# A change to a kernel

A Trainium2 kernel in raw Bass. Each change is traced through the code before it is run; then its result is given, and at the end why.

## The inputs

From the reference program:

~~~python
kernel_name = 'mk_gnn_resnorm_d2_gnn_r32_6c0a6a'
~~~

The reference program's inputs, by name, type and shape:

~~~text
x: float32 [3125, 128]
src: int32 [50000]
dst: int32 [50000]
edge_weight: float32 [50000]
L0_gnn_W_msg: float32 [128, 128]
L0_gnn_b_msg: float32 [128]
L0_gnn_W_ih: float32 [384, 128]
L0_gnn_W_hh: float32 [384, 128]
L0_gnn_b_ih: float32 [384]
L0_gnn_b_hh: float32 [384]
L1_gnn_We0: float32 [256, 128]
L1_gnn_be0: float32 [128]
L1_gnn_Wn0: float32 [256, 128]
L1_gnn_bn0: float32 [128]
L1_gnn_We1: float32 [384, 128]
L1_gnn_be1: float32 [128]
L1_gnn_Wn1: float32 [256, 128]
L1_gnn_bn1: float32 [128]
L1_gnn_We2: float32 [384, 128]
L1_gnn_be2: float32 [128]
L1_gnn_Wn2: float32 [256, 128]
L1_gnn_bn2: float32 [128]
~~~

## The kernel

This version passes the check below. Parts that the changes do not touch are left out, as marked.

~~~python
from contextlib import ExitStack
import concourse.bass as bass
from concourse import mybir
F32 = mybir.dt.float32
BF16 = mybir.dt.bfloat16
F16 = mybir.dt.float16
I32 = mybir.dt.int32
U8 = mybir.dt.uint8
U32 = mybir.dt.uint32
ALU = mybir.AluOpType
ACT = mybir.ActivationFunctionType
AXIS_X = mybir.AxisListType.X
P = 128
NODES = 3125
EDGES = 50000
D = 128
GRU_STEPS = 5
EPS = 1e-5
WINDOWS = -(-NODES // P)
PADDED = WINDOWS * P
LAST = NODES - (WINDOWS - 1) * P
TILES = -(-EDGES // P)
TCH = 4
SPANS = 8
SPAN = -(-NODES // SPANS)
SPAN_COLS = -(-SPAN // 4) * 4
BAND = P // SPANS
BANDS = -(-NODES // BAND)
BAND_STEPS = EDGES // P + BANDS
HOT_BATCH = 8
BAND_ROOM = -(-BAND_STEPS // HOT_BATCH) * HOT_BATCH
SPAN_MUL, SPAN_SHIFT = 1341, 19
QUAD = 4
QUADS = -(-(EDGES // P + WINDOWS) // QUAD)
STEPS = QUADS * QUAD
SORT_STEPS = 128
SORT_QUADS = 43
SORT_TILES = SORT_QUADS * QUAD
REST_STEPS = STEPS - SORT_STEPS
REST_QUADS = REST_STEPS // QUAD
SLOTS = SORT_QUADS + REST_QUADS
TRIPLES = REST_QUADS // 2
EXTRA_EVERY = TRIPLES // (SORT_QUADS - TRIPLES)
ALL_TILES = 759
ROW_SLOTS = 4
RECORD = 5
HOT_CHUNKS = (0, 8, 24, 48, REST_QUADS)
CHUNK = 512
CHUNKS = -(-NODES // CHUNK)
NO_NODE = 4095
class Marks:
    def __init__(self, sem, base=0):
        self.sem, self.base, self.n = sem, base, 0
    def on(self, ins):
        self.n += 1
        ins.then_inc(self.sem, 1)
        return self.base + self.n
def build(nc, x, xT, src, dst, edge_weight, W_msgT, b_msg, W_ihT, W_hhT, b_ih, b_hh,
          We0, be0, Wn0, bn0, We1, be1, Wn1, bn1, We2, be2, Wn2, bn2, out, debug=None):
    ctx = ExitStack()
    with ctx:
        psum = ctx.enter_context(nc.psum_tensor("psum", [P, 8, CHUNK], F32))
        def sb(name, shape, dt):
            return ctx.enter_context(nc.sbuf_tensor(name, shape, dt))
        keep = {
            "ident": sb("ident", [P, P], F32),
            "ones": sb("ones", [P, P], F32),
            "lane_f": sb("lane_f", [P, 1], F32),
            "col_f": sb("col_f", [P, P], F32),
            "list_i": sb("list_i", [1, SORT_QUADS, 4 * QUAD], I32),
# ... lines 71 to 75 left out
        keep["placed"] = ctx.enter_context(nc.semaphore("placed"))
        keep["sorted_got"] = ctx.enter_context(nc.semaphore("sorted_got"))
        hT = sb("hT", [P, PADDED], F32)
        dst_rows = nc.dram_tensor("dst_rows", (STEPS * P,), BF16, kind="Internal").ap()
        records = nc.dram_tensor("records", ((ALL_TILES + SORT_STEPS) * P, RECORD), F32, kind="Internal").ap()
        keep["records"] = records
        tables = [nc.dram_tensor(f"{name}_table", (P, STEPS), dt, kind="Internal").ap()
                  for name, dt in (("src", I32), ("dst", F32), ("weight", F32))]
        with ExitStack() as l0:
            def l0_sb(name, shape, dt):
                return l0.enter_context(nc.sbuf_tensor(name, shape, dt))
# ... lines 87 to 109 left out
        keep["hot_all"] = sb("hot_all", [P, REST_STEPS * P], BF16)
        keep["hot_in"] = [ctx.enter_context(nc.semaphore(f"hot_in{i}")) for i in range(len(HOT_CHUNKS) - 1)]
        keep["w_ab"] = sb("w_ab", [P, 2 * D], F32)
        keep["b_rep_e"] = sb("b_rep_e", [P, D], F32)
        keep["first_in"] = ctx.enter_context(nc.semaphore("first_in"))
# ... lines 115 to 120 left out
def clear_semaphores(nc):
    used = sorted(int(n) for n in nc.released_uncleared_semaphores)
    with nc.Block() as block:
        @block.sync
        def _(sp):
            start = 0
            for i in range(1, len(used) + 1):
                if i == len(used) or used[i] != used[i - 1] + 1:
                    sp.sem_clear(range(used[start], used[i - 1] + 1))
                    start = i
def step_tables(nc, src, dst, edge_weight, l0_inputs, psum, keep, hT, params, dst_rows, tables):
    xT, W_msgT, b_msg, W_ihT, W_hhT, b_ih, b_hh = l0_inputs
    with ExitStack() as ctx:
        def sb(name, shape, dt):
            return ctx.enter_context(nc.sbuf_tensor(name, shape, dt))
        def sem(name):
            return ctx.enter_context(nc.semaphore(name))
        W = WINDOWS
# ... lines 139 to 149 left out
        HALF = BANDS // 2
        OTHERS = W - 1
# ... lines 152 to 170 left out
        S, T = SORT_STEPS, SORT_TILES
# ... lines 172 to 198 left out
        SORT_BANK, CHAINED = 7, 4
# ... lines 200 to 220 left out
        def _(pool):
# ... lines 222 to 233 left out
            nc.gpsimd.memset(keep["record_of"][:], 0.0).then_inc(pad_on, 1)
        def over_banks(bank, n):
            return psum[:, bank:bank + 2, :].rearrange("p b c -> p (b c)")[:, 0:n]
        def sort_on_dve(dve, v, after):
# ... lines 238 to 315 left out
            def after(ins):
                dve.wait_ge(vec, v.on(ins))
# ... lines 318 to 320 left out
            v.on(nc.vector.tensor_copy(keep["lane_f"][:], lane_i[:]))
# ... lines 322 to 325 left out
                v.on(nc.vector.tensor_scalar(lane_q[:, q:q + 1], keep["lane_f"][:], float(q * P), None,
                                             ALU.add))
# ... lines 328 to 408 left out
        def _(pe):
            ones = keep["ones"]
            def over_tiles(out, lhsT, rhs):
                for q in range(TCH):
                    mm = nc.tensor.matmul(out, lhsT(q), rhs(q), start=(q == 0), stop=(q == TCH - 1))
                return mm
# ... lines 415 to 463 left out
            def below(i):
                a = i * CHAINED
                n = min(CHAINED, W - a)
                return a, n, psum[:, i, 0:n * S]
# ... lines 468 to 482 left out
            nc.tensor.matmul(psum[0:W, SORT_BANK, 192:192 + S], first_place[0:W, :], win_steps[0:W, :],
                             start=False, stop=True).then_inc(bases, 1)
            pe.wait_ge(vec, done["step_base"])
            for i in range(chains):
# ... lines 487 to 498 left out
        def _(sp):
            sp.wait_ge(padded, 3)
            for n, dram in (("dst", dst), ("src", src), ("weight", edge_weight)):
                full = dram[0:q_full * P * P].rearrange("(q r p) -> r q p", p=P, r=P)
                sp.dma_start(raw[n][:, 0:q_full, :], full).then_inc(edges_in[n], 16)
                part = dram[q_full * P * P:whole * P].rearrange("(r p) -> r p", p=P)
                sp.dma_start(raw[n][0:q_rows, q_full, :], part).then_inc(edges_in[n], 16)
                tail = dram[whole * P:EDGES].rearrange("(r p) -> r p", r=1)
                sp.dma_start(raw[n][q_rows:q_rows + 1, q_full, 0:rest], tail).then_inc(edges_in[n], 16)
# ... lines 508 to 530 left out
def build_adjacency(nc, psum, keep, adj):
    with ExitStack() as ctx:
        def sb(name, shape, dt):
            return ctx.enter_context(nc.sbuf_tensor(name, shape, dt))
        def sem(name):
            return ctx.enter_context(nc.semaphore(name))
        MOVES, BATCHES, STAGES, BANKS, AT_ONCE, PE_AT_ONCE = 12, 3, 6, 8, 28, 28
        span_h, key_h, place_f = keep["span_h"], keep["key_h"], keep["place_f"]
        src_hot = sb("src_hot", [P, MOVES, SPAN_COLS], F16)
        dst_hot = sb("dst_hot", [P, BATCHES, HOT_BATCH, P], F16)
# ... lines 541 to 551 left out
        def _(pool):
            nc.gpsimd.memset(zeros[:], 0.0).then_inc(zeroed, 1)
            pool.wait_ge(zeroed, 1)
            last = (BANDS - 1) % SPANS * BAND + BAND
            nc.gpsimd.memset(adj[last:P, WINDOWS - 1, :], 0.0).then_inc(zeroed, 1)
            for s in range(SORT_STEPS):
                if s:
                    pool.wait_ge(counted, s * (BAND_STEPS // SORT_STEPS))
                nc.gpsimd.indirect_dma_start(
                    out=keep["records"],
                    out_offset=bass.IndirectOffsetOnAxis(ap=keep["place_i"][:, s:s + 1].bitcast(U32), axis=0),
                    in_=keep["record_of"][:, s, :], in_offset=None).then_inc(keep["placed"], 16)
        @block.vector
        def _(dve):
            for s in range(BAND_STEPS):
                if s % HOT_BATCH == 0:
# ... lines 568 to 570 left out
                    nc.vector.tensor_tensor(
                        dst_hot[:, b % BATCHES, :, :],
                        span_h[:, 0:P].unsqueeze(1).broadcast_to([P, HOT_BATCH, P]),
                        key_h[:, s:s + HOT_BATCH].unsqueeze(2).broadcast_to([P, HOT_BATCH, P]),
                        ALU.is_equal).then_inc(dst_on, 1)
                if s >= MOVES:
                    dve.wait_ge(counted, s - MOVES + 1)
                nc.vector.tensor_scalar(src_hot[:, s % MOVES, :], span_h, place_f[:, s:s + 1], None,
                                        ALU.is_equal).then_inc(src_on, 1)
        @block.tensor
        def _(pe):
# ... lines 582 to 633 left out
def chunk_width(c):
    return min(CHUNK, NODES - c * CHUNK)
def group_tiles(g):
    return range(4 * g, min(4 * g + 4, WINDOWS))
def gated_steps(nc, psum, keep, hT, params, adj):
    with ExitStack() as ctx:
        def sb(name, shape, dt):
            return ctx.enter_context(nc.sbuf_tensor(name, shape, dt))
        def sem(name):
            return ctx.enter_context(nc.semaphore(name))
# ... lines 644 to 658 left out
        high = sem("high")
# ... lines 660 to 669 left out
        M_BANKS, AGG_BANK = (0, 1, 2), 3
        R_BANK, Z_BANK, IN_BANK, HN_BANK = 4, 5, 6, 7
        AHEAD = len(M_BANKS)
        EARLY = 5
        EXPONENT, TOP, TWICE = 0x7F800000, float((127 + 127 + 14) << 23), float((127 + 127) << 23)
# ... lines 675 to 677 left out
        def _(dve):
            m = Marks(setup)
            def after(ins):
                dve.wait_ge(setup, m.on(ins))
# ... lines 682 to 701 left out
            def scale(s, g):
                k = len(group_tiles(g))
                dve.wait_ge(messages, s * CHUNKS + g + 1)
                nc.vector.scalar_tensor_tensor(
                    out=scaled_m[:, g % 2, 0:k * P].rearrange("p (t d) -> p t d", d=P),
                    in0=psum[:, M_BANKS[g % AHEAD], 0:k * P].rearrange("p (t d) -> p t d", d=P),
                    scalar=scales[:, 0:1], in1=b_rep[:].unsqueeze(1).broadcast_to([P, k, D]),
                    op0=ALU.mult, op1=ALU.add).then_inc(scaled, 1)
            def split(s, g):
                k = len(group_tiles(g))
                dve.wait_ge(high, s * CHUNKS + g + 1)
                nc.vector.tensor_tensor(parts[:, 4 * g:4 * g + k, 1, :],
                                        scaled_m[:, g % 2, 0:k * P].rearrange("p (t d) -> p t d", d=P),
                                        parts[:, 4 * g:4 * g + k, 0, :], ALU.subtract).then_inc(low, 1)
            def split_groups(s, groups):
                if groups[0] or not isinstance(s, int):
                    dve.wait_ge(low, s * CHUNKS + groups[0])
                scale(s, groups[0])
                for g in groups[1:]:
                    if g >= 2:
                        dve.wait_ge(low, s * CHUNKS + g - 1)
                    scale(s, g)
                    split(s, g - 1)
                split(s, groups[-1])
# ... lines 726 to 746 left out
            def step(s, last):
                first = s * CHUNKS
                split_groups(s, range(EARLY, CHUNKS))
                with dve.Fori(0, CHUNKS - 2) as c:
                    gate(first + c + 1, bass.ds(c * CHUNK, CHUNK), CHUNK)
                if not last:
                    split_groups(s + 1, range(AHEAD))
                c = CHUNKS - 1
                gate(first + c, slice((c - 1) * CHUNK, c * CHUNK), CHUNK)
                if not last:
                    split_groups(s + 1, range(AHEAD, EARLY))
                gate(first + c + 1, slice(c * CHUNK, NODES), chunk_width(c))
# ... lines 759 to 763 left out
        def _(pe):
            def make_messages(s, g):
                pe.wait_ge(h_new, s * CHUNKS + g + 1)
                if g >= AHEAD:
                    pe.wait_ge(scaled, s * CHUNKS + g - AHEAD + 1)
                for i, t in enumerate(group_tiles(g)):
                    mm = nc.tensor.matmul(psum[:, M_BANKS[g % AHEAD], i * P:(i + 1) * P],
                                          hT[:, t * P:(t + 1) * P], w_msg[:], start=True, stop=True)
                mm.then_inc(messages, 1)
            def sum_over(cols, n_cols, windows):
                for w in windows:
                    for part in range(2):
                        mm = nc.tensor.matmul(psum[:, AGG_BANK, 0:n_cols], parts[:, w, part, :],
                                              adj[:, w, cols], start=(w == 0 and part == 0),
                                              stop=(w == WINDOWS - 1 and part == 1))
                return mm
            def sum_chunk(at, cols, n_cols):
                pe.wait_ge(agg_out, at - 1)
                sum_over(cols, n_cols, range(WINDOWS)).then_inc(summed, 1)
            def gate_products(at, slot, cols, n_cols):
                pe.wait_ge(h_new, at + CHUNKS - 1)
                for bank, g, alone in ((R_BANK, 0, False), (Z_BANK, 1, False), (HN_BANK, 2, True)):
                    nc.tensor.matmul(psum[:, bank, 0:n_cols], w_hh[:, g * D:(g + 1) * D], hT[:, cols],
                                     start=True, stop=alone)
                pe.wait_ge(agg_out, at)
                for bank, g, alone in ((R_BANK, 0, False), (Z_BANK, 1, False), (IN_BANK, 2, True)):
                    mm = nc.tensor.matmul(psum[:, bank, 0:n_cols], w_ih[:, g * D:(g + 1) * D],
                                          agg[:, slot, 0:n_cols], start=alone, stop=True)
                mm.then_inc(gates, 1)
# ... lines 793 to 796 left out
            def sum_groups(s, groups, to_make):
                for g in groups:
                    pe.wait_ge(low, s * CHUNKS + g + 1)
                    mm = sum_over(slice(0, CHUNK), CHUNK, group_tiles(g))
                    if g + AHEAD in to_make:
                        make_messages(s, g + AHEAD)
                return mm
            def start_step(s):
                for g in range(AHEAD):
                    make_messages(s, g)
# ... lines 807 to 829 left out
        def _(act):
            def split(s, g):
                k = len(group_tiles(g))
                act.wait_ge(scaled, s * CHUNKS + g + 1)
                nc.scalar.activation(parts[:, 4 * g:4 * g + k, 0, :],
                                     scaled_m[:, g % 2, 0:k * P].rearrange("p (t d) -> p t d", d=P),
                                     ACT.Copy).then_inc(high, 1)
            def take_sum(at, slot, n_cols):
                act.wait_ge(summed, at)
                nc.scalar.activation(agg[:, slot, 0:n_cols], psum[:, AGG_BANK, 0:n_cols],
                                     ACT.Copy, scale=scales[:, 1:2]).then_inc(agg_out, 1)
            def gate(at, n_cols):
                act.wait_ge(gates, at)
                act.wait_ge(h_new, at + CHUNKS - 1)
                nc.scalar.activation(r[:, 0:n_cols], psum[:, R_BANK, 0:n_cols], ACT.Sigmoid,
                                     bias=b_rz[:, 0:1]).then_inc(r_on, 1)
                nc.scalar.activation(z[:, 0:n_cols], psum[:, Z_BANK, 0:n_cols], ACT.Sigmoid,
                                     bias=b_rz[:, 1:2]).then_inc(z_on, 1)
                act.wait_ge(n_pre, at)
                nc.scalar.activation(n[:, 0:n_cols], n[:, 0:n_cols], ACT.Tanh,
                                     bias=b_i[:, 2:3]).then_inc(n_on, 1)
# ... lines 851 to 877 left out
            step(GRU_STEPS - 1, last=True)
def load_hot(engine, hot_all, hot_in, dst_rows, i):
    a, b = HOT_CHUNKS[i] * QUAD * P, HOT_CHUNKS[i + 1] * QUAD * P
    skip = SORT_STEPS * P
    engine.dma_start(hot_all[:, a:b], dst_rows[skip + a:skip + b].rearrange("(a n) -> a n", a=1)
                     .broadcast_to([P, b - a])).then_inc(hot_in[i], 16)
def add_and_norm(nc, tag, v, base, result, psum, keep, hT, dst_rows=None, first_loads=()):
    with ExitStack() as ctx:
        def sb(name, shape, dt):
            return ctx.enter_context(nc.sbuf_tensor(name + tag, shape, dt))
        def sem(name):
            return ctx.enter_context(nc.semaphore(name + tag))
        BATCHES = (range(0, 1), range(1, 3), range(3, 5), range(5, 7))
# ... lines 891 to 904 left out
        def tiles(batch):
            return range(group_tiles(batch[0])[0], group_tiles(batch[-1])[-1] + 1)
        def parts(dram, batch):
            a, b = tiles(batch)[0], tiles(batch)[-1] + 1
            whole = min(b, full)
            yield v[:, a:whole, :], dram[a * P:whole * P, :].rearrange("(t p) d -> p t d", p=P)
            if b > full:
                yield v[0:LAST, full, :], dram[full * P:NODES, :]
# ... lines 913 to 975 left out
        def _(act):
# ... lines 977 to 984 left out
            if result is None:
                for g in range(CHUNKS):
                    n = chunk_width(g)
                    act.wait_ge(back, g + 1)
                    nc.scalar.activation(hT[:, g * CHUNK:g * CHUNK + n], psum[:, g, 0:n],
                                         ACT.Copy).then_inc(back_out, 1)
def edge_layers(nc, weights, psum, keep, hT, dst_rows, tables, debug):
    with ExitStack() as ctx:
        def sb(name, shape, dt):
            return ctx.enter_context(nc.sbuf_tensor(name, shape, dt))
        t = {
            "q_parts": sb("q_parts", [P, WINDOWS, 3, D], BF16),
            "agg_t": sb("agg_t", [P, PADDED], F32),
            "p_sb": sb("p_sb", [P, WINDOWS, D], F32),
            "dst_loc": sb("dst_loc", [P, REST_STEPS], F32),
            "weight": sb("weight", [P, REST_STEPS], F32),
            "src_i": sb("src_i", [P, REST_STEPS], I32),
        }
        t["rows_in"] = [ctx.enter_context(nc.semaphore(f"rows{j}")) for j in range(ROW_SLOTS)]
        t["over_row_in"] = [ctx.enter_context(nc.semaphore(f"over_row_in{i}")) for i in range(len(weights))]
        t["sorted_rows"] = nc.dram_tensor("sorted_rows", (SORT_TILES, 2, P), U8, kind="Internal").ap()
        t["hot_all"], t["hot_in"] = keep["hot_all"], keep["hot_in"]
        t["w_ab"], t["b_rep_e"] = keep["w_ab"], keep["b_rep_e"]
        for name, shape in (("w_n", [P, 2, D]), ("b_n", [P, 1])):
            t[name] = sb(name, shape, F32)
        p_dram = nc.dram_tensor("p_dram", (NODES, D), F32, kind="Internal").ap()
        e_dram = [nc.dram_tensor(f"e{i}_dram", (SLOTS, P, QUAD * P), F32, kind="Internal").ap()
                  for i in range(2)]
        over_dram = [nc.dram_tensor(f"over{i}_dram", (ALL_TILES - SORT_TILES, P, P), F32, kind="Internal").ap()
# ... lines 1014 to 1025 left out
def weight_loads(t, update, products):
    loads = []
    if update is not None:
        Wn, bn = update
        loads += [(t["w_n"][:], Wn.rearrange("(h p) d -> p h d", p=P)),
                  (t["b_n"][:], bn.rearrange("(p a) -> p a", a=1))]
    if products is not None:
        We, be = products
        loads += [(t["w_ab"][:, 0:D], We[0:D, :]), (t["w_ab"][:, D:2 * D], We[D:2 * D, :]),
                  (t["b_rep_e"][:], be.rearrange("(a n) -> a n", a=1).broadcast_to([P, D]))]
    return loads
def node_stage(nc, tag, update, products, psum, hT, t, p_dram, tables=None, keep=None):
    with ExitStack() as ctx:
        def sb(name, shape, dt):
            return ctx.enter_context(nc.sbuf_tensor(name + tag, shape, dt))
        def sem(name):
            return ctx.enter_context(nc.semaphore(name + tag))
        RESIDUES = 3
        residue = sb("residue_q", [P, RESIDUES, 2, D], F32)
# ... lines 1045 to 1048 left out
        p_out = sem("p_out")
        high, mid = sem("q_high"), sem("q_mid")
        resid, low = sem("q_resid"), sem("q_low")
        stored = sem("p_stored")
        tabs = sem("tabs_in")
        made = sem("made")
        turned = sem("turned_s")
        turned_on = sem("turned_on")
        pairs = [range(a, min(a + 2, WINDOWS)) for a in range(0, WINDOWS, 2)] if products else []
        N = len(pairs)
        q_parts, p_sb = t["q_parts"], t["p_sb"]
        P_BANKS, U_BANKS = 6, 2
        def bank(i, half):
            k = len(pairs[i])
            return psum[:, i % P_BANKS, 0:k * 2 * D].rearrange("p (k h d) -> p k h d", k=k, h=2)[:, :, half, :]
        block = ctx.enter_context(nc.Block())
        @block.sync
        def _(sp):
            if tables is not None:
                for i, to in enumerate((t["src_i"], t["dst_loc"], t["weight"])):
                    sp.dma_start(to[:], tables[i][:, SORT_STEPS:STEPS]).then_inc(tabs, 16)
                sp.wait_ge(turned_on, 2)
# ... lines 1071 to 1073 left out
            if products:
                starts = (0, 4, 7, 10, N - 1)
                for a, b in zip(starts, starts[1:]):
                    sp.wait_ge(p_out, b)
                    sp.dma_start(p_dram[a * 2 * P:b * 2 * P, :].rearrange("(t p) d -> p t d", p=P),
                                 p_sb[:, a * 2:b * 2, :]).then_inc(stored, 16)
                sp.wait_ge(p_out, N)
                sp.dma_start(p_dram[(WINDOWS - 1) * P:NODES, :],
                             p_sb[0:LAST, WINDOWS - 1, :]).then_inc(stored, 16)
                sp.wait_ge(stored, 16 * len(starts))
        @block.gpsimd
        def _(pool):
            if products and not update:
                nc.gpsimd.memset(t["agg_t"][:], 0.0).then_inc(made, 1)
            if products and update:
                pool.wait_ge(updated, CHUNKS)
                nc.gpsimd.memset(t["agg_t"][:], 0.0).then_inc(made, 1)
            if tables is not None:
                pool.wait_ge(tabs, 80)
        @block.tensor
        def _(pe):
            def new_x(c):
                n = chunk_width(c)
                o = psum[:, P_BANKS + c % U_BANKS, 0:n]
                if c >= U_BANKS:
                    pe.wait_ge(x_on, c - U_BANKS + 1)
                nc.tensor.matmul(o, t["w_n"][:, 0, :], hT[:, c * CHUNK:c * CHUNK + n],
                                 start=True, stop=False)
                nc.tensor.matmul(o, t["w_n"][:, 1, :], t["agg_t"][:, c * CHUNK:c * CHUNK + n],
                                 start=False, stop=True).then_inc(updated, 1)
            if tables is not None:
                pe.wait_ge(keep["sorted_got"], 16)
                for b, (a, n) in enumerate(((0, P), (P, SORT_TILES - P))):
                    for f in range(2):
                        mm = nc.tensor.transpose(psum[0:n, P_BANKS + b, f * P:(f + 1) * P],
                                                 keep["sorted_in"][:, a:a + n, f], keep["ident"][:])
                    mm.then_inc(turned, 1)
# ... lines 1111 to 1114 left out
                    new_x(c)
            for i, pair in enumerate(pairs):
                if update:
                    pe.wait_ge(x_on, i // 2 + 1)
                if i >= P_BANKS:
                    pe.wait_ge(p_out, i - P_BANKS + 1)
                    pe.wait_ge(resid, i - P_BANKS + 1)
                for k, w in enumerate(pair):
                    mm = nc.tensor.matmul(psum[:, i % P_BANKS, k * 2 * D:(k + 1) * 2 * D],
                                          hT[:, w * P:(w + 1) * P], t["w_ab"][:], start=True, stop=True)
                mm.then_inc(product, 1)
                if update and i % 2 == 0 and i // 2 + U_BANKS < CHUNKS:
                    new_x(i // 2 + U_BANKS)
        @block.scalar
        def _(act):
            def take_x(c):
                n = chunk_width(c)
                act.wait_ge(updated, c + 1)
                nc.scalar.activation(hT[:, c * CHUNK:c * CHUNK + n], psum[:, P_BANKS + c % U_BANKS, 0:n],
                                     ACT.Relu, bias=t["b_n"][:, 0:1]).then_inc(x_on, 1)
            def second_part(i):
                a, k = pairs[i][0], len(pairs[i])
                act.wait_ge(resid, i + 1)
                nc.scalar.activation(q_parts[:, a:a + k, 1, :], residue[:, i % RESIDUES, 0:k, :],
                                     ACT.Copy).then_inc(mid, 1)
            if update:
                for c in range(CHUNKS if not products else U_BANKS):
                    take_x(c)
            for i, pair in enumerate(pairs):
                a, k = pair[0], len(pair)
                act.wait_ge(product, i + 1)
                nc.scalar.activation(q_parts[:, a:a + k, 0, :], bank(i, 1), ACT.Copy).then_inc(high, 1)
                if update and i % 2 == 0 and i // 2 + U_BANKS < CHUNKS:
                    take_x(i // 2 + U_BANKS)
                if i >= 1:
                    second_part(i - 1)
            if pairs:
                second_part(N - 1)
        @block.vector
        def _(dve):
            def third_part(i):
                a, k = pairs[i][0], len(pairs[i])
                dve.wait_ge(mid, i + 1)
                nc.vector.tensor_tensor(q_parts[:, a:a + k, 2, :], residue[:, i % RESIDUES, 0:k, :],
                                        q_parts[:, a:a + k, 1, :], ALU.subtract).then_inc(low, 1)
            if tables is not None:
                for b, n in enumerate((P, SORT_TILES - P)):
                    dve.wait_ge(turned, b + 1)
                    nc.vector.tensor_scalar(
                        turned_rows[0:n, b, :, :],
                        psum[0:n, P_BANKS + b, 0:2 * P].rearrange("p (f l) -> p f l", f=2), 200.0, None,
                        ALU.min).then_inc(turned_on, 1)
            if tables is not None:
                dve.wait_ge(keep["first_in"], 48)
            for i, pair in enumerate(pairs):
                a, k = pair[0], len(pair)
                dve.wait_ge(high, i + 1)
                if i >= RESIDUES:
                    dve.wait_ge(low, i - RESIDUES + 1)
                nc.vector.tensor_tensor(residue[:, i % RESIDUES, 0:k, :], bank(i, 1), q_parts[:, a:a + k, 0, :],
                                        ALU.subtract).then_inc(resid, 1)
                nc.vector.tensor_tensor(p_sb[:, a:a + k, :], bank(i, 0),
                                        t["b_rep_e"][:].unsqueeze(1).broadcast_to([P, k, D]),
                                        ALU.add).then_inc(p_out, 1)
                if i >= 1:
                    third_part(i - 1)
            if pairs:
                third_part(N - 1)
def edge_pass(nc, tag, nth, Wc, psum, keep, t, is_first, p_dram, e_before, e_after, over_before,
              over_after, next_loads, dst_rows):
    with ExitStack() as ctx:
        def sb(name, shape, dt):
            return ctx.enter_context(nc.sbuf_tensor(name + tag, shape, dt))
        def sem(name):
            return ctx.enter_context(nc.semaphore(name + tag))
        WIDE = QUAD * P
        LAG = 2
        ROWS, BEFORE, AFTER, LOADED, PAIRS, OWN = ROW_SLOTS, 3, 3, 2, 2, 2
        w_c = sb("w_c", [P, D], F32)
        rows = sb("rows", [P, ROWS, WIDE], F32)
        own = sb("own", [P, OWN, WIDE], F32)
        before = sb("before", [P, BEFORE, WIDE], F32)
        after = sb("after", [P, AFTER, WIDE], F32)
        hot_w = sb("hot_w", [P, LAG + 1, QUAD, P], F32)
        pair_rows = sb("pair_rows", [P, LOADED, 2 * WIDE], U8)
        pair_src = sb("pair_src", [P, PAIRS, QUAD, P], F32)
        pair_dst = sb("pair_dst", [P, PAIRS, QUAD, P], BF16)
        hot_all = t["hot_all"]
        over_rec = sb("over_rec", [P, RECORD], F32)
        over_src = sb("over_src", [P, 1], I32)
        over_win = sb("over_win", [1, 1], I32)
        over_row = sb("over_row", [P, D], F32)[:]
        over_hot = sb("over_hot", [P, P], F32)[:]
        over_hot_w = sb("over_hot_w", [P, P], F32)[:]
        over_turned = sb("over_turned", [P, P], BF16)[:]
        over_in = sb("over_in", [P, P], F32)[:]
        over_out = sb("over_out", [P, P], F32)[:]
        w_in = sem("w_in")
        rows_in = t["rows_in"]
        before_in = [sem(f"before{j}") for j in range(BEFORE)]
        stored = [sem(f"stored{j}") for j in range(AFTER)]
        pair_in = [sem(f"pair{j}") for j in range(LOADED)]
        next_in = sem("next_in")
        hot_t_on = sem("hot_t_on")
        pair_on = sem("pair_on")
        spread = sem("spread")
        added = sem("added")
# ... lines 1222 to 1242 left out
        E_BANKS, T_BANKS, A_BANKS = (0, 1, 2), (3, 4), (5, 6, 7)
# ... lines 1244 to 1250 left out
        def sorted_of(q):
            return sorted_slots.index(q) if order[q][0] == "sorted" else None
        def tiles_of(i):
            return order[sorted_slots[i]][1]
        def rest_of(q):
            return order[q][1]
        def slot_of(b):
            return rest_slots[b]
        def lists(i, first, engine):
            end = 4 * QUAD if i < TRIPLES else 2 * QUAD
            _, values = nc.values_load_multi_w_load_instructions(
                keep["list_i"][0:1, i, first:end], engines=(engine,), min_val=0, max_val=WINDOWS - 1,
                skip_runtime_bounds_check_because="a window's number is a count of at most all the windows but one")
            return values
        def overflow(engine):
            return nc.values_load(keep["over_i"][0:1, 0:1], engines=(engine,), min_val=0,
                                  max_val=ALL_TILES - SORT_TILES)
        def over_window(engine):
            return nc.values_load(over_win[0:1, 0:1], engines=(engine,), min_val=0, max_val=WINDOWS - 1)
        def window_at(q):
            return 0 if sorted_of(q) is not None else (rest_of(q) % 2 + 1) * QUAD
        def e_of(q):
            i = sorted_of(q)
            return rows[:, rest_of(q) % ROWS, :] if i is None else own[:, i % OWN, :]
# ... lines 1275 to 1277 left out
            def further_rows():
                with pool.Fori(0, overflow(mybir.EngineType.Pool)) as i:
                    pool.wait_ge(over_hots_on, i * 4 + 4)
                    pool.sem_inc(over_gathering, 1)
                    nc.gpsimd.indirect_dma_start(
                        out=over_row, out_offset=None, in_=p_dram,
                        in_offset=bass.IndirectOffsetOnAxis(ap=over_src[:].bitcast(U32), axis=0),
                    ).then_inc(over_row_in, 16)
# ... lines 1286 to 1301 left out
        def _(sp):
            def load_pair(i):
                sp.dma_start(pair_rows[:, i % LOADED, :],
                             t["sorted_rows"][tiles_of(i) * QUAD:(tiles_of(i) + 1) * QUAD, :, :].rearrange("(a t) f l -> a (t f l)", a=1)
                             .broadcast_to([P, 2 * WIDE])).then_inc(pair_in[i % LOADED], 16)
            def load_before(q):
                sp.dma_start(before[:, q % BEFORE, :], e_before[q]).then_inc(before_in[q % BEFORE], 16)
            def store_after(q):
                sp.wait_ge(after_on, q + 1)
                sp.dma_start(e_after[q], after[:, q % AFTER, :]).then_inc(stored[q % AFTER], 16)
            sp.dma_start(over_rec[:], keep["records"][SORT_TILES * P:(SORT_TILES + 1) * P, :]).then_inc(over_rec_in, 16)
            for i in range(LOADED):
# ... lines 1314 to 1318 left out
            with sp.Fori(0, overflow(mybir.EngineType.SP)) as i:
# ... lines 1320 to 1327 left out
                sp.wait_ge(over_agg_on, i + 1)
                sp.dma_start(over_rec[:], keep["records"][bass.ds(i * P + (SORT_TILES + 1) * P, P), :]
                             ).then_inc(over_rec_in, 16)
                sp.wait_ge(over_rec_in, i * 16 + 32)
                sp.sem_inc(over_kept, 1)
            for to, dram in next_loads:
                sp.dma_start(to, dram).then_inc(next_in, 16)
            for q in range(SLOTS):
                i = sorted_of(q)
                if i is not None and i + LOADED < SORT_QUADS:
                    sp.wait_ge(pair_on, 2 * (i + 1))
                    load_pair(i + LOADED)
                if e_before is not None and q + BEFORE < SLOTS:
                    sp.wait_ge(spread, q + 1)
                    load_before(q + BEFORE)
                if e_after is not None and q >= LAG:
                    store_after(q - LAG)
            if e_after is not None:
# ... lines 1346 to 1348 left out
            if e_after is not None:
                for j in range(AFTER):
                    sp.wait_ge(stored[j], 16 * len(range(j, SLOTS, AFTER)))
        @block.tensor
        def _(pe):
            if e_before is not None:
                pe.wait_ge(w_in, 16)
            def products(q, values):
                i, b = sorted_of(q), rest_of(q)
                if q >= len(E_BANKS) and sorted_of(q - len(E_BANKS)) is not None:
                    pe.wait_ge(e_on, q - len(E_BANKS) + 1)
                elif q >= len(E_BANKS):
                    pe.wait_ge(added, rest_of(q - len(E_BANKS)) + 1)
                if i is not None:
                    pe.wait_ge(pair_on, 2 * (i + 1))
                elif is_first:
                    pe.wait_ge(hot_t_on, b + 1)
                if e_before is not None:
                    pe.wait_ge(before_in[q % BEFORE], 16 * (q // BEFORE + 1))
                for m in range(QUAD):
                    o = psum[:, E_BANKS[q % len(E_BANKS)], m * D:(m + 1) * D]
                    if i is not None:
                        nc.tensor.matmul(o, pair_src[:, i % PAIRS, m, :], t["p_sb"][:, bass.ds(values[m], 1), :],
                                         start=True, stop=False)
                        hot, window = pair_dst[:, i % PAIRS, m, :], values[QUAD + m]
                    else:
                        s = (b * QUAD + m) * P
                        hot, window = hot_all[:, s:s + P], values[(b % 2 + 2) * QUAD + m]
                    for part in range(3):
                        mm = nc.tensor.matmul(o, hot, t["q_parts"][:, bass.ds(window, 1), part, :],
                                              start=(part == 0 and i is None),
                                              stop=(part == 2 and e_before is None))
                    if e_before is not None:
                        mm = nc.tensor.matmul(o, before[:, q % BEFORE, m * P:(m + 1) * P], w_c[:],
                                              start=False, stop=True)
                mm.then_inc(spread, 1)
            def turn_and_sum(q):
                e = e_of(q)
# ... lines 1387 to 1404 left out
            def further_tiles():
                with pe.Fori(0, overflow(mybir.EngineType.PE)) as i:
                    pe.wait_ge(over_hots_on, i * 4 + 4)
                    nc.tensor.transpose(psum[:, T_BANKS[0], 0:P], over_hot, keep["ident"][:]).then_inc(over_turn, 1)
                    window = over_window(mybir.EngineType.PE)
                    if over_before is not None:
# ... lines 1411 to 1435 left out
        def _(act):
# ... lines 1437 to 1439 left out
            def relu(q):
                i = sorted_of(q)
                if i is None:
                    act.wait_ge(added, rest_of(q) + 1)
                    source = e_of(q)
                else:
                    act.wait_ge(spread, q + 1)
                    if i >= OWN:
                        act.wait_ge(summed, sorted_slots[i - OWN] + 1)
                    source = psum[:, E_BANKS[q % len(E_BANKS)], 0:WIDE]
                nc.scalar.activation(e_of(q), source, ACT.Relu).then_inc(e_on, 1)
            def take(q):
                act.wait_ge(e_turned, q + 1)
                if q >= AFTER:
                    act.wait_ge(stored[q % AFTER], 16 * (q // AFTER))
                nc.scalar.activation(after[:, q % AFTER, :], psum[:, T_BANKS[q % len(T_BANKS)], 0:WIDE],
                                     ACT.Copy).then_inc(after_on, 1)
            with act.Fori(0, overflow(mybir.EngineType.Activation)) as i:
                act.wait_ge(over_turn, i + 1)
                nc.scalar.activation(over_turned, psum[:, T_BANKS[0], 0:P], ACT.Copy).then_inc(over_turned_on, 1)
                act.wait_ge(over_added, i + 1)
                nc.scalar.activation(over_row, over_row, ACT.Relu).then_inc(over_e_on, 1)
                if over_after is not None:
                    act.wait_ge(over_summed, i + 1)
                    nc.scalar.activation(over_out, psum[:, T_BANKS[1], 0:P], ACT.Copy).then_inc(over_after_on, 1)
            for q in range(SLOTS):
                relu(q)
# ... lines 1467 to 1472 left out
        def _(dve):
            def turned_hot(b):
                if b in HOT_CHUNKS:
                    dve.wait_ge(t["hot_in"][HOT_CHUNKS.index(b)], 16)
                hot = hot_all[:, b * WIDE:(b + 1) * WIDE]
                nc.vector.tensor_scalar(hot, hot, keep["lane_f"][:, 0:1], None, ALU.is_equal
                                        ).then_inc(hot_t_on, 1)
            def paired_hot(i):
                dve.wait_ge(pair_in[i % LOADED], 16 * (i // LOADED + 1))
                if i >= PAIRS:
                    dve.wait_ge(spread, sorted_slots[i - PAIRS] + 1)
                for f, hot in enumerate((pair_src, pair_dst)):
                    row = pair_rows[:, i % LOADED, :].rearrange("p (m f l) -> p m f l", m=QUAD, f=2)[:, :, f, :]
                    nc.vector.tensor_scalar(hot[:, i % PAIRS, :, :], row, keep["lane_f"][:, 0:1], None,
                                            ALU.is_equal).then_inc(pair_on, 1)
            def weighted_hot(q, m):
                i = sorted_of(q)
                if i is None:
                    s = rest_of(q) * QUAD + m
                    of, weight = t["dst_loc"][:, s:s + 1], t["weight"][:, s:s + 1]
                else:
                    of, weight = (keep["sorted_in"][:, tiles_of(i) * QUAD + m, f:f + 1] for f in (1, 2))
                nc.vector.tensor_scalar(hot_w[:, q % (LAG + 1), m, :], keep["col_f"][:], of, weight, ALU.is_equal,
                                        ALU.mult).then_inc(hot_on, 1)
            def add(q):
                b = rest_of(q)
                row = rows[:, b % ROWS, :]
                dve.wait_ge(spread, q + 1)
                earlier = nth * len(range(b % ROWS, REST_QUADS, ROWS))
                dve.wait_ge(rows_in[b % ROWS], 16 * QUAD * (earlier + b // ROWS + 1))
                nc.vector.tensor_tensor(row, psum[:, E_BANKS[q % len(E_BANKS)], 0:WIDE], row,
                                        ALU.add).then_inc(added, 1)
            def gather_up(q, m, window):
                if q or m:
                    dve.wait_ge(agg_on, q * QUAD + m)
                a = t["agg_t"][:, bass.ds(window * P, P)]
                nc.vector.tensor_tensor(a, psum[:, A_BANKS[q % len(A_BANKS)], m * P:(m + 1) * P], a,
                                        ALU.add).then_inc(agg_on, 1)
# ... lines 1511 to 1517 left out
            with dve.Fori(0, overflow(mybir.EngineType.DVE)) as i:
# ... lines 1519 to 1521 left out
                nc.vector.tensor_scalar(over_hot, keep["col_f"][:], over_rec[:, 1:2], None,
                                        ALU.is_equal).then_inc(over_hots_on, 1)
                nc.vector.tensor_scalar(over_hot_w, keep["col_f"][:], over_rec[:, 1:2], over_rec[:, 2:3],
                                        ALU.is_equal, ALU.mult).then_inc(over_hots_on, 1)
                dve.wait_ge(over_hots_on, i * 4 + 4)
                dve.wait_ge(over_row_in, i * 16 + 16)
# ... lines 1528 to 1559 left out
_INS = ["x", "src", "dst", "edge_weight", "L0_gnn_W_msg", "L0_gnn_b_msg", "L0_gnn_W_ih", "L0_gnn_W_hh",
# ... lines 1561 to 1563 left out
_TRANSPOSED = ("L0_gnn_W_msg", "L0_gnn_W_ih", "L0_gnn_W_hh")
def kernel(**inputs):
# ... lines 1566 to 1576 left out
    for name, a in laid:
        arrays[f"in_{name}"] = a
        args.append(nc.dram_tensor(f"in_{name}", a.shape, mybir.dt.from_np(a.dtype),
                                   kind="ExternalInput").ap())
    out = nc.dram_tensor("out", (NODES, D), F32, kind="ExternalOutput").ap()
# ... lines 1582 to 1585 left out
~~~

## The check

Each version is built for the chip and then run in the instruction-level simulator with its race detector on. The run must end, and the outputs must be finite and agree with the reference within bounds. A version can fail by a data race, a semaphore race, a deadlock, NaN or inf, wrong values, a read of memory that it has not written, or a refusal by the build. The simulator fills memory that was never written with NaN and refuses most reads of bytes that still belong to an earlier tile.

## Change 1, to the kernel above

~~~diff
--- before.py
+++ after.py
@@ -996,6 +996,7 @@
             "q_parts": sb("q_parts", [P, WINDOWS, 3, D], BF16),
             "agg_t": sb("agg_t", [P, PADDED], F32),
             "p_sb": sb("p_sb", [P, WINDOWS, D], F32),
+            "q_sb": sb("q_sb", [P, WINDOWS, D], F32),
             "dst_loc": sb("dst_loc", [P, REST_STEPS], F32),
             "weight": sb("weight", [P, REST_STEPS], F32),
             "src_i": sb("src_i", [P, REST_STEPS], I32),
@@ -1056,7 +1057,8 @@
         turned_on = sem("turned_on")
         pairs = [range(a, min(a + 2, WINDOWS)) for a in range(0, WINDOWS, 2)] if products else []
         N = len(pairs)
-        q_parts, p_sb = t["q_parts"], t["p_sb"]
+        q_parts, p_sb, q_sb = t["q_parts"], t["p_sb"], t["q_sb"]
+        q_kept = sem("q_kept")
         P_BANKS, U_BANKS = 6, 2
         def bank(i, half):
             k = len(pairs[i])
@@ -1119,6 +1121,7 @@
                 if i >= P_BANKS:
                     pe.wait_ge(p_out, i - P_BANKS + 1)
                     pe.wait_ge(resid, i - P_BANKS + 1)
+                    pe.wait_ge(q_kept, i - P_BANKS + 1)
                 for k, w in enumerate(pair):
                     mm = nc.tensor.matmul(psum[:, i % P_BANKS, k * 2 * D:(k + 1) * 2 * D],
                                           hT[:, w * P:(w + 1) * P], t["w_ab"][:], start=True, stop=True)
@@ -1144,6 +1147,7 @@
                 a, k = pair[0], len(pair)
                 act.wait_ge(product, i + 1)
                 nc.scalar.activation(q_parts[:, a:a + k, 0, :], bank(i, 1), ACT.Copy).then_inc(high, 1)
+                nc.scalar.activation(q_sb[:, a:a + k, :], bank(i, 1), ACT.Copy).then_inc(q_kept, 1)
                 if update and i % 2 == 0 and i // 2 + U_BANKS < CHUNKS:
                     take_x(i // 2 + U_BANKS)
                 if i >= 1:
@@ -1197,17 +1201,15 @@
         after = sb("after", [P, AFTER, WIDE], F32)
         hot_w = sb("hot_w", [P, LAG + 1, QUAD, P], F32)
         pair_rows = sb("pair_rows", [P, LOADED, 2 * WIDE], U8)
-        pair_src = sb("pair_src", [P, PAIRS, QUAD, P], F32)
-        pair_dst = sb("pair_dst", [P, PAIRS, QUAD, P], BF16)
+        pair_hot = sb("pair_hot", [P, PAIRS, 2 * WIDE], F32)
         hot_all = t["hot_all"]
         over_rec = sb("over_rec", [P, RECORD], F32)
         over_src = sb("over_src", [P, 1], I32)
         over_win = sb("over_win", [1, 1], I32)
         over_row = sb("over_row", [P, D], F32)[:]
-        over_hot = sb("over_hot", [P, P], F32)[:]
-        over_hot_w = sb("over_hot_w", [P, P], F32)[:]
+        over_hot, over_hot_w = after[:, AFTER - 1, 0:P], after[:, AFTER - 1, P:2 * P]
         over_turned = sb("over_turned", [P, P], BF16)[:]
-        over_in = sb("over_in", [P, P], F32)[:]
+        over_in = after[:, AFTER - 1, 2 * P:3 * P]
         over_out = sb("over_out", [P, P], F32)[:]
         w_in = sem("w_in")
         rows_in = t["rows_in"]
@@ -1335,7 +1337,7 @@
             for q in range(SLOTS):
                 i = sorted_of(q)
                 if i is not None and i + LOADED < SORT_QUADS:
-                    sp.wait_ge(pair_on, 2 * (i + 1))
+                    sp.wait_ge(pair_on, i + 1)
                     load_pair(i + LOADED)
                 if e_before is not None and q + BEFORE < SLOTS:
                     sp.wait_ge(spread, q + 1)
@@ -1360,7 +1362,7 @@
                 elif q >= len(E_BANKS):
                     pe.wait_ge(added, rest_of(q - len(E_BANKS)) + 1)
                 if i is not None:
-                    pe.wait_ge(pair_on, 2 * (i + 1))
+                    pe.wait_ge(pair_on, i + 1)
                 elif is_first:
                     pe.wait_ge(hot_t_on, b + 1)
                 if e_before is not None:
@@ -1368,16 +1370,16 @@
                 for m in range(QUAD):
                     o = psum[:, E_BANKS[q % len(E_BANKS)], m * D:(m + 1) * D]
                     if i is not None:
-                        nc.tensor.matmul(o, pair_src[:, i % PAIRS, m, :], t["p_sb"][:, bass.ds(values[m], 1), :],
-                                         start=True, stop=False)
-                        hot, window = pair_dst[:, i % PAIRS, m, :], values[QUAD + m]
+                        src_hot, dst_hot = (pair_hot[:, i % PAIRS, (2 * m + f) * P:(2 * m + f + 1) * P] for f in range(2))
+                        nc.tensor.matmul(o, src_hot, t["p_sb"][:, bass.ds(values[m], 1), :], start=True, stop=False)
+                        mm = nc.tensor.matmul(o, dst_hot, t["q_sb"][:, bass.ds(values[QUAD + m], 1), :],
+                                              start=False, stop=e_before is None)
                     else:
                         s = (b * QUAD + m) * P
-                        hot, window = hot_all[:, s:s + P], values[(b % 2 + 2) * QUAD + m]
-                    for part in range(3):
-                        mm = nc.tensor.matmul(o, hot, t["q_parts"][:, bass.ds(window, 1), part, :],
-                                              start=(part == 0 and i is None),
-                                              stop=(part == 2 and e_before is None))
+                        window = values[(b % 2 + 2) * QUAD + m]
+                        for part in range(3):
+                            mm = nc.tensor.matmul(o, hot_all[:, s:s + P], t["q_parts"][:, bass.ds(window, 1), part, :],
+                                                  start=part == 0, stop=(part == 2 and e_before is None))
                     if e_before is not None:
                         mm = nc.tensor.matmul(o, before[:, q % BEFORE, m * P:(m + 1) * P], w_c[:],
                                               start=False, stop=True)
@@ -1481,10 +1483,8 @@
                 dve.wait_ge(pair_in[i % LOADED], 16 * (i // LOADED + 1))
                 if i >= PAIRS:
                     dve.wait_ge(spread, sorted_slots[i - PAIRS] + 1)
-                for f, hot in enumerate((pair_src, pair_dst)):
-                    row = pair_rows[:, i % LOADED, :].rearrange("p (m f l) -> p m f l", m=QUAD, f=2)[:, :, f, :]
-                    nc.vector.tensor_scalar(hot[:, i % PAIRS, :, :], row, keep["lane_f"][:, 0:1], None,
-                                            ALU.is_equal).then_inc(pair_on, 1)
+                nc.vector.tensor_scalar(pair_hot[:, i % PAIRS, :], pair_rows[:, i % LOADED, :],
+                                        keep["lane_f"][:, 0:1], None, ALU.is_equal).then_inc(pair_on, 1)
             def weighted_hot(q, m):
                 i = sorted_of(q)
                 if i is None:
~~~

### Trace

1. The diff, hunk by hunk.
- `edge_layers`: new SBUF tensor `q_sb`, [128, 25, 128] F32.
- `node_stage`: binds `q_sb`, adds semaphore `q_kept`.
- TensorE in `node_stage`: a third wait, on `q_kept`, before bank `i % P_BANKS` is reused.
- ScalarE in `node_stage`: a second copy out of `bank(i, 1)`, into `q_sb`, incrementing `q_kept`.
- `edge_pass`: `pair_src` and `pair_dst` become one F32 `pair_hot` [128, 2, 1024]; `over_hot`, `over_hot_w`, `over_in` become columns 0:128, 128:256, 256:384 of `after[:, 2]`.
- SP and TensorE: the `pair_on` waits go from `2 * (i + 1)` to `i + 1`.
- `products`: a sorted slot uses two F32 matmuls (`p_sb`, `q_sb`); a rest slot keeps three BF16 parts.
- `paired_hot`: one `tensor_scalar` in place of two.

2. Counts. WINDOWS = 25, so `pairs` has N = 13 entries, the last `range(24, 25)` with k = 1. `bank(i, half)` lies in PSUM bank `i % 6` on all 128 partitions. With k = 2 it spans 512 columns viewed as (k h d): half 0 is columns 0:128 and 256:384, half 1 is columns 128:256 and 384:512. Both halves are in one bank.

3. Who touches bank `i % 6` in the passing code, and in what order? TensorE writes it, and `mm.then_inc(product, 1)` sits on the last matmul. ScalarE runs `act.wait_ge(product, i + 1)` and reads half 1, incrementing `high`. VectorE runs `dve.wait_ge(high, i + 1)`, then reads `bank(i, 1)` for `residue` and `bank(i, 0)` for `p_sb`. That chain is write, ScalarE read, VectorE reads, each behind a semaphore attached to the instruction before. The wait on `high` is what keeps the two readers out of the bank at the same time.

4. Does the new copy keep that chain? ScalarE now issues, for pair i:
`activation(q_parts[:, a:a + k, 0, :], bank(i, 1), ACT.Copy).then_inc(high, 1)`
`activation(q_sb[:, a:a + k, :], bank(i, 1), ACT.Copy).then_inc(q_kept, 1)`
`high` rises at the end of the first. Trip i = 0: `high` reaches 1, VectorE passes `dve.wait_ge(high, 1)`; the `low` wait applies only for i >= 3. VectorE reads bank 0, columns 128:256 and 384:512. ScalarE has no wait between its two copies, so the second reads the same columns of bank 0 with nothing between it and VectorE's read.

5. Is there a line that orders them? VectorE's printed waits in `node_stage` are on `turned`, `first_in`, `high`, `low` and `mid`; `q_kept` is waited on only by TensorE. The `mid` wait in `third_part(i - 1)` comes after both bank reads of trip i. In the other direction, ScalarE's `act.wait_ge(resid, i + 1)` in `second_part(i)` comes a trip after the new copy. Middle trip i = 6, bank 0 again: VectorE waits for `high` >= 7 and `low` >= 4; `low` = 4 follows `mid` = 4, which ScalarE issued in trip 4, before the copy of trip 6. Last trip i = 12, bank 0, k = 1: waits `high` >= 13 and `low` >= 10, the same gap. No trip has an ordering edge.

6. Do two reads count? The Trainium skill, "PSUM — Partial Sum Buffer", states that any two different engines on one bank and 32-partition quadrant at once raise the collision error, a ScalarE read against a VectorE read included, on the same or on disjoint columns, and that colliding readers mostly get wrong data. Both accesses cover all four quadrants of bank `i % 6`. This is an unordered pair in every pair trip of every `node_stage` with `products`, first at i = 0.

7. Bank reuse by TensorE. For i = 6: waits `p_out`, `resid`, `q_kept` >= 1; for i = 12: >= 7. `q_kept` gets one increment per trip from ScalarE alone, 13 in all. Beyond ScalarE's earlier work, the copy of trip i needs only `product` >= i + 1, so `q_kept` = 1 is reachable before TensorE stands at i = 6. No cycle forms, and the new read is covered against the overwrite by `pe.wait_ge(q_kept, i - P_BANKS + 1)`.

8. Neighbours on ScalarE. The two copies read one source and write different tensors. `take_x` follows and reads banks 6 and 7, behind `act.wait_ge(updated, c + 1)`. An F32 PSUM read with an F32 SBUF write is legal for ScalarE.

9. Who writes `q_sb` before `products` reads it? The 13 trips cover windows 0:2, 2:4, up to 24:25, all 25 on 128 partitions. The read is in `edge_pass`, a different `nc.Block()`. No printed line waits for `q_kept` = 13 by name; the calls in `edge_layers` that sequence the blocks are left out, so this edge stays unjudged.

10. `pair_on`. `paired_hot(i)` now increments once, so after i = 0 the value is 1 and after i = 42 it is 43. SP waits `i + 1` before `load_pair(i + 2)` refills `pair_rows[:, i % 2]`; TensorE waits `i + 1` before reading `pair_hot[:, i % 2]`. Both match. Reuse of the slot is held by `dve.wait_ge(spread, sorted_slots[i - PAIRS] + 1)`, and `mm` still names the last matmul of the slot. Lines 1222 to 1242 and the tails of the engine bodies are left out.

11. Layout of `pair_hot`. The old view was "p (m f l)" with m = 4, f = 2, l = 128, so block (m, f) starts at (2m + f) * 128. The new slice `(2 * m + f) * P` agrees: m = 0 gives 0 and 128, m = 3 gives 768 and 896, ending at 1024. Windows `values[m]` and `values[QUAD + m]` are unchanged. Both matmul operands are F32. Flags: `start=True` on the first matmul of each m, `stop` on the second or on the `before` matmul; each group closes before the next `start`. `q_sb` holds the value whose three parts were summed before, so values agree within rounding.

12. Aliases in `after[:, 2]`. `over_hot` and `over_hot_w` are written by VectorE in the overflow loop before `pe.wait_ge(over_hots_on, i * 4 + 4)`. `take(2)` first overwrites slot 2, behind `act.wait_ge(e_turned, 3)`, which TensorE raises from the main loop. The Trainium skill, "TensorE: Matmul & The Clock Gate", has matmuls complete in program order, so TensorE readers issued earlier are done by then. The call of `further_tiles` and the uses of `over_in` are left out. The three column ranges are disjoint.

13. Space per partition. Added: `q_sb` 12800 bytes, `pair_hot` 8192. Removed: `pair_src` 4096, `pair_dst` 2048, three `over_` tiles 1536. Net 13312 more in `edge_pass`. REST_STEPS = 416 - 128 = 288, so `hot_all` is 73728; `hT` 12800; `q_parts` 19200; `agg_t`, `p_sb`, `q_sb` 38400; tables 3456; `w_ab`, `b_rep_e`, `w_n` 2560; `edge_pass` tiles about 42000. That is near 192000 plus the `keep` tensors, some of which are left out, against about 208 KiB (212992). The total cannot be formed; that sum leaves about 20000 bytes for the `keep` tensors and what is left out.

14. Weighing. The printed lines show one fault that holds on every schedule: the new ScalarE read of `bank(i, 1)` and VectorE's reads of the same bank have no edge between them. It is met in the first `node_stage`, at i = 0, before any `edge_pass` change runs. A refusal for space is possible but not shown, and a race on the `after` aliases would come later. A pass would need the detector to let two unordered reads of one bank through. The forecast is a PSUM bank conflict.

Verdict before the run: it fails with a data race (chance of passing: 17 in 100).

### Result

The version failed with a data race.

~~~text
PsumBankConflict: PSUM bank conflict (core 0): DVE READ(psum) and the earlier Activation READ(psum) both use PSUM bank 0, partitions 0-31, and nothing orders them: the earlier instruction is Activation instruction #583 and engine DVE is only synchronized with Activation instructions through #582.
Prior Instruction I-15518 : ACT Activation out=[dt.float32@q_sb_set:[[3200, 128], [1, 256]]] in=[dt.float32@psum_set+128:[[4096, 128], [256, 2], [1, 128]], 0, 1, 0] func=ActivationFunctionType.Copy  update:S[q_kept_first]++1
Current Instruction I-15589 : DVE TensorTensor wait:S[q_high_first]>=1 out=[dt.float32@residue_q_first_set:[[768, 128], [1, 256]]] in=[dt.float32@psum_set+128:[[4096, 128], [256, 2], [1, 128]], dt.bfloat16@q_parts_set:[[9600, 128], [384, 2], [1, 128]]] op=AluOpType.subtract  update:S[q_resid_first]++1
~~~

## Trying a fix

Steps 4 and 5 found it: Activation #583 is the `q_sb` copy incrementing `q_kept_first`, while #582, through `q_high_first`, is all that releases DVE's `residue` read in bank 0. VectorE must also wait for `q_kept`; that covers its `p_sb` read too.

~~~diff
--- before.py
+++ after.py
@@ -1174,4 +1174,5 @@
                 a, k = pair[0], len(pair)
                 dve.wait_ge(high, i + 1)
+                dve.wait_ge(q_kept, i + 1)
                 if i >= RESIDUES:
                     dve.wait_ge(low, i - RESIDUES + 1)
~~~

In each of the 13 trips both VectorE reads now follow both ScalarE copies. `q_kept` reaches `i + 1` needing only `product` and earlier trips, so no cycle forms. The whole program evidently built, so space is settled. What the first fault may hide is the aliases in `after[:, 2]`, whose uses are partly left out, and the new F32 products. A pass is likelier than not. Chance of passing: 77 in 100.

The patched version passed the check.

The run confirms that the `q_kept` wait removes the reported conflict and that no second fault followed; the patched version was not run on a chip. The patch cures the fault and keeps the whole change. Raising `high` from the second copy would be another place, untested. No run tested the other hunks alone, such as the `after` aliases.

## Why change 1 failed

The deciding rule is in the message and in the Trainium skill, "PSUM — Partial Sum Buffer": two engines may not use one bank and quadrant at once, reads against reads included. Before the change the `q_parts` copy was ScalarE's only read of that bank per trip, so `high` covered it. On a chip an overlap raises the collision error and readers mostly get wrong data (not run).

The trace in hindsight. Step 4 decided it, and step 6 supplied the read-against-read rule. Steps 9, 10, 12 and 13 rested on left-out lines. The failing version built and ran, which settles the space doubt of step 13. The patched version differs only by one wait in `node_stage`, so the later read of `q_sb`, the `pair_on` counts and the `after[:, AFTER - 1]` aliases stand in it and passed the simulator's check; that settles nothing about the chip.

To carry over. When a change adds a ScalarE or VectorE access, a read included, to a PSUM bank that another engine also uses in the same quadrant, check that the two accesses are ordered, whichever comes first. Where the other engine comes second and a semaphore wait is what orders it, the count of that wait must be reached only after the last such access. A wait added only for TensorE's reuse of the bank does not order the two readers.
